# A change to a kernel

A Trainium2 kernel in raw Bass. Each change is traced through the code before it is run; then its result is given, and at the end why.

## The inputs

From the reference program:

~~~python
kernel_name = 'mk_cond_resid_d4_seqx_r4_b1aca9'
~~~

The reference program's inputs, by name, type and shape:

~~~text
x: float32 [64, 64, 256]
cond_8: float32 [64, 8]
L0_cond_skill_gate: float32 [8, 256, 1024]
L0_cond_skill_up: float32 [8, 256, 1024]
L0_cond_skill_down: float32 [8, 1024, 256]
L0_cond_shared_gate: float32 [256, 1024]
L0_cond_shared_up: float32 [256, 1024]
L0_cond_shared_down: float32 [1024, 256]
L1_cond_weight: float32 [8, 256, 256]
L1_cond_mask: float32 [256, 256]
L1_cond_bias: float32 [256]
L2_cond_W_base: float32 [256, 256]
L2_cond_b_base: float32 [256]
L2_cond_As: float32 [8, 16, 256]
L2_cond_Bs: float32 [8, 256, 16]
L3_cond_W_up: float32 [8, 512, 256]
L3_cond_b_up: float32 [8, 512]
L3_cond_W_gate: float32 [8, 512, 256]
L3_cond_b_gate: float32 [8, 512]
L3_cond_W_down: float32 [8, 256, 512]
L3_cond_b_down: float32 [8, 256]
~~~

## The kernel

This version passes the check below. Parts that the changes do not touch are left out, as marked.

~~~python
from contextlib import ExitStack
import concourse.bass as bass
from concourse import mybir
F32 = mybir.dt.float32
F32R = mybir.dt.float32r
I32 = mybir.dt.int32
ALU = mybir.AluOpType
ACT = mybir.ActivationFunctionType
AX = mybir.AxisListType
P = 128
NB, S, D = 64, 64, 256
E = 8
# ... lines 13 to 15 left out
NSH = NB // 2
NR0 = (2 * NB + E) // 2
FIRST = 4
EARLY = 16
LATE = NSH - EARLY
UE, UL = EARLY // 2, LATE // 2
NU = NSH // 2
TURNLESS = 2 * (EARLY - FIRST)
S0, S1 = EARLY, EARLY + NR0
# ... lines 25 to 27 left out
G3 = (NB + E) // 2
# ... lines 29 to 38 left out
NBIAS = 2 * I3 + D
BSLOTS = NBIAS // D
NGATHER = 8
# ... lines 42 to 45 left out
def build(nc, x, xT, cond, condT, w0, w1, mask, b1, w2, b2, w3, b3, out):
    mixes = nc.dram_tensor("mixes", (WPIECES, P, NU * P), F32, kind="Internal").ap()
    x3 = nc.dram_tensor("x3", (NB, S, D), F32, kind="Internal").ap()
    with ExitStack() as ctx:
        def sb(name, shape, dt=F32):
            return ctx.enter_context(nc.sbuf_tensor(name, shape, dt))
        def sem(name):
            return ctx.enter_context(nc.semaphore(name))
# ... lines 54 to 59 left out
        routing = sb("routing", [P, 1720])
# ... lines 61 to 102 left out
        iota_slot = rt[:, 0:SLOTS0]
        T1, T2, TW = (rt[:, 136 * k:136 * k + 136] for k in range(1, 4))
        T3 = rt[:, 544:616]
        small = rt[:, 616:900]
        tri, ones = rt[:, 900:964], rt[:, 964:1092]
        condt = rt[:, 1092:1100]
        passed = rt[:, 1100:1100 + 7 * NR0]
        ended = rt[:, 1600:1600 + NR0]
# ... lines 111 to 115 left out
        tab = [routing[0:1, 2 * NR0 + SLOTS * k:2 * NR0 + SLOTS * (k + 1)] for k in range(5)]
# ... lines 117 to 122 left out
        low_ps = [bank[7], bank[5]]
        turn2_ps = bank[5]
        up3_ps, gate3_ps, out3_ps = bank[0:2], bank[2:4], bank[6:8]
        turn3_ps, turnh_ps = bank[4], bank[5]
        first_in = [sem(f"first_in{i}") for i in range(6)]
# ... lines 128 to 134 stand in the diff
        mixed_in = [sem(f"mixed_in{k}") for k in range(2)]
        mixed_out = [sem(f"mixed_out{k}") for k in range(2)]
        spilled = [sem(f"spilled{k}") for k in range(NSTAGE)]
        zeros_made = sem("zeros_made")
        route_step = sem("route_step")
# ... lines 140 to 154 left out
        down_done, acc_done, add_step = sem("down_done"), sem("acc_done"), sem("add_step")
        cross_done, join_step, x1_done, t1_done = sem("cross_done"), sem("join_step"), sem("x1_done"), sem("t1_done")
        x1t_done, l1_done = sem("x1t_done"), sem("l1_done")
        z_done, kept_done, t2_done = sem("z_done"), sem("kept_done"), sem("t2_done")
# ... lines 159 to 161 left out
        x3_done, x3_stored = sem("x3_done"), sem("x3_stored")
        gathered_in = [sem(f"gathered_in{k}") for k in range(NGATHER)]
# ... lines 164 to 175 left out
        def _(sp):
            def load_x(g, p, slot=None):
                for j in range(2):
# ... lines 179 to 183 left out
                    sp.dma_start(dst, xT[bass.ds(b, 1)].rearrange("a p c s -> p (a c) s")).then_inc(xraw_in[p], 16)
# ... lines 185 to 189 left out
            def first_piece(i):
                sp.dma_start(first_raw[i], w0[0, :, i * PIECE:(i + 1) * PIECE]).then_inc(first_in[i], 16)
            def spill(n):
                for k in range(2):
                    sp.wait_ge(mixed_out[k], 2 * n + 2)
                sp.dma_start(mixes[n], staged[n % NSTAGE]).then_inc(spilled[n % NSTAGE], 16)
            def load_mix(u, buffer, after=None):
                if after is not None:
                    sp.wait_ge(l1_done, after)
                src = mixes.rearrange("q p (u n) -> u p q n", u=NU)[bass.ds(u, 1)].rearrange("a p q n -> p (a q) n")
                sp.dma_start(mats[buffer].rearrange("p (q n) -> p q n", q=WPIECES), src).then_inc(mix_in[buffer], 16)
            sp.dma_start(condt, cond).then_inc(cond_in, 16)
# ... lines 202 to 208 left out
            for e in range(E):
                sp.dma_start(y_rep[e::E, :], condT[e:e + 1, :].broadcast_to([P // E, NB])).then_inc(cond_rows_in, 16)
            sp.wait_ge(xl_done, 1)
            load_x(2, 0)
            home_x(1)
            sp.wait_ge(xl_done, 2)
# ... lines 215 to 219 left out
            def load_shared(g):
                sp.wait_ge(xl_done, g - 1)
                load_x(g, g % 2)
                home_x(g - 2)
            def load_skill(g, p):
                sp.wait_ge(xl_done, g - 1)
# ... lines 226 to 238 left out
            sp.wait_ge(tables_ready, 1)
# ... lines 240 to 245 left out
            for dst, src in ((b12, b1), (b2s, b2)):
                sp.dma_start(dst, src.rearrange("(a d) -> a d", a=1).broadcast_to([P, D])).then_inc(biases_in, 16)
# ... lines 248 to 253 left out
            def load_late(t):
                for k in range(2):
                    sp.wait_ge(xl_done, S1 + 2 * t + k - 1)
                    load_x(EARLY + 2 * t + k, k)
            def store_x3(n, u):
                sp.wait_ge(x3_done, 2 * n + 2)
                sp.dma_start(x3.rearrange("(u t j) s d -> u (j s) t d", t=2, j=2)[bass.ds(u, 1)]
                             .rearrange("a p t d -> p (a t) d"),
                             x3out.rearrange("p (t d) -> p t d", t=2)).then_inc(x3_stored, 16)
            load_late(0)
            load_late(1)
            sp.wait_ge(down_done, 2 * S1)
            load_mix(0, 0)
            load_mix(1, 1)
            load_late(2)
            load_mix(UE, 0, after=2)
            store_x3(0, 0)
            load_mix(2, 1, after=4)
            store_x3(1, 1)
            load_mix(UE + 1, 0, after=6)
            with sp.Fori(2, UL - 1) as k:
                load_late(k + 1)
                store_x3(2 * k - 2, UE - 2 + k)
# ... lines 277 to 301 stand in the diff
            def put(i, p):
                batches = [sp.value_load(dest3[0:1, bass.ds(2 * i + j, 1)], min_val=0, max_val=NB + SLOTS3 - 1)
                           for j in range(2)]
                sp.wait_ge(y_done, i + 1)
# ... lines 306 to 313 stand in the diff
                    gather(NGATHER * ring + q + NGATHER, q)
            for i in range((G3 - NGATHER) // NGATHER * NGATHER, G3):
                put(i, i % 2)
                if i + NGATHER < G3:
                    gather(i + NGATHER, i % NGATHER)
            for k in range(2):
                sp.wait_ge(out_done[k], 32 * (G3 // 2))
        @block.gpsimd
        def _(pool):
# ... lines 323 to 325 left out
            iota(iota_slot, [[1, SLOTS0]], 0, 0)
            iota(small[:, 0:E], [[1, E]], -E, 0)
            iota(small[:, 8:9], [[0, 1]], -NONE, 1)
# ... lines 329 to 332 left out
            pool.memset(ident[:, :], 0.0).then_inc(consts_made, 1)
            pool.wait_ge(consts_made, 1)
            pool.affine_select(out=tri, in_=tri, compare_op=ALU.is_gt, fill=0.0, base=0,
                               pattern=[[1, NB]], channel_multiplier=-1)
            pool.affine_select(out=ident[:, :], in_=ident[:, :], compare_op=ALU.not_equal, fill=1.0,
                               base=0, pattern=[[-1, P]], channel_multiplier=1).then_inc(consts_made, 1)
# ... lines 339 to 342 left out
            def split(k, at, done, first):
                hi, lo = Wh[:, at:at + PIECE], Wl[:, at:at + PIECE]
                pool.tensor_tensor(hi, raw[:, k, :], ones_like(PIECE), ALU.mult).then_inc(done, 1)
                pool.wait_ge(done, first + 1)
                pool.tensor_tensor(lo, raw[:, k, :], hi.bitcast(F32), ALU.subtract).then_inc(done, 1)
# ... lines 348 to 355 left out
            pool.tensor_tensor(y_diag, y_rep.unsqueeze(2).broadcast_to([P, NB, 4]),
                               diag.unsqueeze(1).broadcast_to([P, NB, 4]), ALU.mult).then_inc(y_step, 1)
            pool.wait_ge(y_step, 1)
            flat = acc[:, NB - 2, :]
            pool.tensor_tensor(yB, flat, ones_like(2 * P), ALU.mult).then_inc(y_step, 1)
# ... lines 361 to 367 left out
            for n in range(WPIECES):
                m, k = n // 2, n // 2 % 2
                if n % 2 == 0:
                    pool.wait_ge(raw_in[k], 16 * (m // 2) + 16)
                    pool.wait_ge(raw_in[2], 16 * m + 16)
                    pool.tensor_tensor(raw[:, k, :], raw[:, k, :], raw[:, 2, :], ALU.mult).then_inc(masked, 1)
# ... lines 374 to 389 left out
            def expert(turn, slot, this, after=None, end=None, stacks=False):
                if end is not None:
                    pool.wait_ge(down_done, end)
# ... lines 393 to 413 left out
            pool.memset(acc[:, NSH:NB + 1, :], 0.0).then_inc(zeros_made, 1)
            pool.wait_ge(down_done, 2 * EARLY)
# ... lines 416 to 420 left out
            expert(E - 1, 0, expert_at(chosen0, E - 1, E), 0,
                   end=pool.value_load(end0[0:1, E - 3:E - 2], min_val=2 * EARLY, max_val=2 * S1))
            expert(E, 1, 0, end=pool.value_load(end0[0:1, E - 2:E - 1], min_val=2 * EARLY, max_val=2 * S1))
            at_raw = [before[k] + 32 * (E + 1) for k in range(NRAW)]
            load(2, w2)
            pool.wait_ge(down_done, 2 * S1)
            pool.wait_ge(raw_in[2], at_raw[2] + 16)
            split(2, L2AT, l2_split, 0)
            def w3_piece(e, m):
                return w3[bass.ds(e, 1), :, m * PIECE:(m + 1) * PIECE].rearrange("a p n -> p (a n)")
            def expert3_in(turn, slot, this, after=None, end=None):
                if end is not None:
                    pool.wait_ge(down3_done, end)
                for m in range(3):
                    q = 3 * turn + m
                    pool.wait_ge(raw_in[q % 2], at_raw[q % 2] + 16 * (q // 2) + 16)
                    split(q % 2, slot * EXP3 + m * PIECE, split3, 2 * q)
                    if m == 0:
                        load(q % 2, w3_piece(this, 2))
                    elif after is not None:
                        load(q % 2, w3_piece(after, m - 1))
# ... lines 442 to 449 stand in the diff
                    after = chosen[(turn + 1) % 2] = expert_at(chosen3, turn + 1, E - 1)
                if turn == 2:
                    pool.wait_ge(lora_done, NSH)
                    pool.wait_ge(primed, 2)
                expert3_in(turn, (turn + 2) % 4, this, after, end=None if turn < 4 else
                           pool.value_load(end3[0:1, turn - 4:turn - 3], min_val=1, max_val=G3 + 1))
        @block.tensor
        def _(pe):
            def route_counts_():
                pe.wait_ge(consts_made, 2)
                pe.wait_ge(route_masks, 1)
                pe.wait_ge(hl_done, 3)
                both = small[:, 64:80]
                pe.matmul(turn_ps[0][0:NB, 0:16], tri, both, start=True, stop=True)
                pe.matmul(turn_ps[0][0:NB, 16:32], ones[:, 0:NB], both, start=True, stop=True).then_inc(route_counts, 1)
            def route_sums_():
                pe.wait_ge(route_slots, 1)
                pe.wait_ge(hl_done, 2 * FIRST - 1)
                colb = small[:, 8:9]
# ... lines 469 to 506 left out
            def down(g, p, h, e, n2, first=False):
# ... lines 508 to 516 left out
                if not isinstance(e, int):
# ... lines 518 to 525 left out
                    mm.then_inc(down_done, 1)
# ... lines 527 to 532 left out
                mm.then_inc(down_done, 1)
# ... lines 534 to 552 left out
            def down_shared(g, q, outs=out_ps, slot=0, out_free=acc_done, freed=None):
                n2 = 2 * g + q
                pe.wait_ge(hl_done, n2 + 1)
                if q == 0:
                    pe.wait_ge(out_free, g if freed is None else freed)
# ... lines 558 to 568 left out
                mm.then_inc(down_done, 1)
# ... lines 570 to 622 left out
            pe.wait_ge(consts_made, 2)
# ... lines 624 to 647 left out
            def down_late(k, q, first=False):
                if first:
                    down_shared(token(k), q, outs=pair_out_ps, slot=1, out_free=acc_done, freed=S1 - 1)
                else:
                    down_shared(token(k), q, outs=pair_out_ps, slot=1, out_free=x1_done, freed=2 * k + 1)
            def turn_x1(n, first=False):
                pe.wait_ge(x1_done, n + 1)
                if first:
                    pe.wait_ge(hl_done, 2 * S1 - 1)
                else:
                    pe.wait_ge(z_done, n)
                for c in range(4):
                    mm = pe.transpose(chunk(side_ps, c), chunk(x1, c), ident[:, :])
                mm.then_inc(t1_done, 1)
            def layer1(n, buffer):
                pe.wait_ge(x1t_done, n + 1)
                pe.wait_ge(mix_in[buffer], 8 * (n - buffer) + 16)
                for pair in range(2):
                    for c in range(DC):
                        m = mats[buffer][:, PIECE * c:PIECE * (c + 1)].rearrange("p (q b r) -> p b q r", q=8, b=4)
                        for j in range(2):
                            ps = side_ps[S * j:S * (j + 1), D * pair:D * (pair + 1)].rearrange("p (q r) -> p q r", q=8)
                            mm = pe.matmul(ps, x1t[:, 2 * pair + c, S * j:S * (j + 1)], m[:, 2 * pair + j],
                                           start=(pair == 0 and c == 0), stop=(c == DC - 1), skip_group_check=True)
                    mm.then_inc(l1_done, 1)
            def turn_x2(n, first=False):
                pe.wait_ge(z_done, n + 1)
                if first:
                    pe.wait_ge(hl_done, 2 * S1)
                else:
                    pe.wait_ge(x3_done, 2 * n)
                for pair in range(2):
                    for c in range(DC):
                        at = 2 * c + pair
                        mm = pe.transpose(chunk(turn2_ps, at), chunk(z, 2 * pair + c), ident[:, :])
                mm.then_inc(t2_done, 1)
            def base(n, first=False):
                pe.wait_ge(x2l_done, 2 * n + 2)
                if first:
                    pe.wait_ge(l2_split, 2)
                    pe.wait_ge(acc_done, S1)
# ... lines 689 to 698 left out
            def lora(n):
                at = L2AT + 3 * D
                for pair in range(2):
                    pe.wait_ge(rl_done, 2 * n + pair + 1)
                    rh, rl = (chunk(t, pair) for t in rsplit)
                    for r, w in ((rh, Wh), (rh, Wl), (rl, Wh)):
                        mm = pe.matmul(low_ps[pair][:, 0:D], r, w[:, at:at + D], start=False, stop=(r is rl),
                                       skip_group_check=True)
                    mm.then_inc(lora_done, 1)
# ... lines 708 to 711 left out
            last = load_expert(S1 - 1)
# ... lines 713 to 722 left out
            layer1(0, 0)
            down_late(0, 1)
            turn_x2(0, first=True)
            up_gate_late(1, 1, 0)
            base(0, first=True)
            def unit(k, xset, last=False):
                n = 2 * k - 1
                down_late(k - 1, 2)
                turn_ranks(n - 1)
                turn_x1(n)
                up_gate_late(k, xset, 1)
                lora(n - 1)
                layer1(n, 1)
                down_late(k - 1, 3)
                turn_x2(n)
                up_gate_late(k, xset, 2)
                base(n)
                down_late(k, 0)
                turn_ranks(n)
                turn_x1(n + 1)
                up_gate_late(k, xset, 3)
                lora(n)
# ... lines 745 to 751 stand in the diff
            with pe.Fori(1, UL // 2 - 1) as two:
                unit(2 * two, 0)
# ... lines 754 to 777 stand in the diff
                    mm = pe.transpose(chunk(turn3_ps, c), chunk(gathered[q], c), ident[:, :])
                mm.then_inc(t3_done, 1)
            def load_expert3(i):
                return pe.value_load(turn3[0:1, bass.ds(i, 1)], min_val=0, max_val=E - 1)
            def up_gate3(i, p, e):
                at = ((e + 2) % 4) * EXP3
                pe.wait_ge(x3l_done, i + 1)
                pe.wait_ge(split3, 6 * e + 4)
                for ps, k, pre, done in ((up3_ps[p], 0, up_pre, up3_done), (gate3_ps[p], 1, gate_pre, gate3_done)):
                    pe.wait_ge(pre, i + 1)
                    for c in range(DC):
                        wh, wl = weights(at + k * PIECE + c * 512, 512)
                        for x, w in ((x3h, wh), (x3h, wl), (x3l, wh)):
                            mm = pe.matmul(ps[:, :], chunk(x, c), w, start=False, stop=(c == 1 and x is x3l),
                                           skip_group_check=True)
                    mm.then_inc(done, 1)
# ... lines 794 to 800 left out
            def down3(i, p, e):
# ... lines 802 to 806 left out
                for c in range(4):
                    wh, wl = weights(at + c * D, D)
                    for h, w in ((h3h, wh), (h3h, wl), (h3l, wh)):
                        mm = pe.matmul(ps, chunk(h, c), w, start=False, stop=(c == 3 and h is h3l),
                                       skip_group_check=True)
                mm.then_inc(down3_done, 1)
            def step3(i, q, before=True, after=True, after2=True, first=False, e_before=None):
                p = q % 2
                if before:
                    down3(i - 1, 1 - p, e_before)
                if after:
                    e_after = load_expert3(i + 1)
                turn_h(i, first=first)
                if after:
                    up_gate3(i + 1, 1 - p, e_after)
                e_before = load_expert3(i)
                if after2:
# ... lines 824 to 831 stand in the diff
                e = step3(i, i, e_before=e)
            down3(3, 1, e)
            with pe.Fori(0, G3 // NGATHER - 1) as ring:
                for k in range(NGATHER):
                    i, q = NGATHER * ring + 4 + k, (4 + k) % NGATHER
                    e = step3(i, q, before=k > 0, e_before=e)
                down3(NGATHER * ring + 3 + NGATHER, 1, e)
            for i in range(G3 - NGATHER, G3):
                e = step3(i, i % NGATHER, before=i > G3 - NGATHER, after=i < G3 - 1, after2=i < G3 - 2, e_before=e)
            down3(G3 - 1, 1, e)
        @block.scalar
        def _(act):
            act.wait_ge(route_max, 1)
            act.activation(small[:, 32:40], condt, ACT.Exp, bias=small[:, 17:18],
                           accum_out=small[:, 18:19]).then_inc(route_exp, 1)
            act.activation(small[:, 283:284], condt[:, 0:1], ACT.Gelu_apprx_tanh)
            def split_x(g, p, free=None, xset=1):
                act.wait_ge(xraw_in[p], 16 * (g - p) + 32)
                if free is not None:
# ... lines 851 to 857 left out
            def hidden_hi(h, n2, first=False, skipped=0):
                act.wait_ge(turn_done, n2 + 1 - skipped)
                if not first:
                    act.wait_ge(down_done, n2 - 1)
                act.activation(hh[h], turn_ps[h][:, :], ACT.Copy).then_inc(hh_done, 1)
            def hidden_hi_shared(h, n2):
                act.wait_ge(hid_done, n2 + 1)
                act.wait_ge(down_done, n2 - 1)
# ... lines 866 to 942 left out
            def hi(arrived, count, dst, src, done, free=None, freed=None):
                act.wait_ge(arrived, count)
# ... lines 945 to 955 left out
            def cross_over(n, u, first=False):
                if first:
                    act.wait_ge(acc_done, S1)
                else:
                    act.wait_ge(z_done, n)
# ... lines 961 to 964 left out
            def x1_out(n):
                act.wait_ge(t1_done, n + 1)
                act.activation(X1[:, :], side_ps[:, :], ACT.Copy).then_inc(x1t_done, 1)
            def x2_hi(n):
                act.wait_ge(t2_done, n + 1)
                for c in range(DC):
                    op = act.activation(x2h[:, 2 * P * c:2 * P * (c + 1)], turn2_ps[:, 2 * P * c:2 * P * (c + 1)],
                                        ACT.Identity, bias=b1c[:, c:c + 1])
                op.then_inc(x2h_done, 1)
            def ranks_hi(n):
                for pair in range(2):
                    act.wait_ge(turnr_done, 2 * n + pair + 1)
                    act.activation(rsplit[0][:, P * pair:P * (pair + 1)], low_ps[pair][:, 3 * P:4 * P], ACT.Copy)\
                        .then_inc(rh_done, 1)
# ... lines 979 to 994 left out
            def unit(k, xset, last=False):
                n = 2 * k - 1
                ranks_hi(n - 1)
                x1_out(n)
# ... lines 999 to 1001 left out
                x2_hi(n)
                cross_over(n + 1, UE - 1 + k)
                if not last:
                    split_unit(k + 1, 1 - xset)
                gelu_late(k, 2)
                ranks_hi(n)
                x1_out(n + 1)
# ... lines 1009 to 1011 left out
                x2_hi(n + 1)
                cross_over(n + 2, NU - 1 if last else k + 1)
                if not last:
                    gelu_late(k + 1, 0)
            unit(1, 1)
            with act.Fori(1, UL // 2 - 1) as two:
                unit(2 * two, 0)
# ... lines 1019 to 1028 stand in the diff
                rows_ = acc[:, bass.ds(BSLOTS * e + part, slots), :].rearrange("p a d -> p (a d)")
                act.activation(ps[:, 0:slots * D], rows_, ACT.Copy).then_inc(done, 1)
            def up_bias(i, p, e, first=False):
                if not first:
                    act.wait_ge(silu_done, i - 1)
                bias_in_psum(e, up3_ps[p], 0, 2, up_pre)
# ... lines 1035 to 1048 left out
            def step3(i, p, before=True, after=True, after2=True, first=False, second=False):
                if before:
                    hi(turnh_done, i, h3h, turnh_ps[:, :], h3h_done,
                       *((None, None) if second else (down3_done, i)))
                silu(i, p, first=first)
                if after2:
                    e = bias_turn(i + 2)
                    up_bias(i + 2, p, e)
                if after:
                    hi(t3_done, i + 2, x3h, turn3_ps[:, 0:D], x3h_done, gate3_done, i + 1)
                if after2:
# ... lines 1060 to 1075 stand in the diff
            step3(G3 - 1, 1, after=False, after2=False)
            hi(turnh_done, G3, h3h, turnh_ps[:, :], h3h_done, down3_done, G3)
        @block.vector
        def _(dve):
            count = [0]
            def done(op):
                count[0] += 1
                op.then_inc(route_step, 1)
                dve.wait_ge(route_step, count[0])
            TT, TS, STT = dve.tensor_tensor, dve.tensor_scalar, dve.scalar_tensor_tensor
            eid = small[:, 0:E]
            colb = small[:, 8:9]
            def col(k):
                return small[:, k:k + 1]
            m1, i1, m2, i2, nm1, ssum, w1c, w2c, rc, pos1, pos2, pos3 = (
                col(k) for k in (16, 19, 20, 21, 17, 18, 22, 23, 24, 25, 26, 27))
            ex, junk = small[:, 32:40], small[:, 40:48]
            M1, M2 = small[:, 48:56], small[:, 56:64]
            both = small[:, 64:80].rearrange("b (a e) -> b a e", a=2)
            Mt, M3 = both[:, 0, :], both[:, 1, :]
            cond2 = small[:, 80:88]
            def first_of(values, top, index, mask):
                done(TS(junk, values, top, None, ALU.is_ge))
                done(TT(junk, junk, eid, ALU.mult))
                done(dve.tensor_reduce(index, junk, AX.X, ALU.min))
                done(TS(mask, eid, index, None, ALU.is_equal))
            def route_choose():
                dve.wait_ge(cond_in, 16)
                done(dve.tensor_reduce(m1, condt, AX.X, ALU.max))
                TS(nm1, m1, -1.0, None, ALU.mult).then_inc(route_max, 1)
                dve.wait_ge(consts_made, 2)
# ... lines 1107 to 1112 left out
            def blocks(k):
                return small[:, k:k + 16].rearrange("b (a e) -> b a e", a=2)
            def route_weights():
                dve.wait_ge(route_exp, 1)
                done(dve.reciprocal(rc, ssum))
                done(TS(ex, ex, rc, None, ALU.mult))
                for m, w in ((M1, w1c), (M2, w2c)):
                    done(TT(junk, ex, m, ALU.mult))
                    done(dve.tensor_reduce(w, junk, AX.X, ALU.add))
                done(TT(rc, w1c, w2c, ALU.add))
                done(dve.reciprocal(rc, rc))
                for w in (w1c, w2c):
                    done(TT(w, w, rc, ALU.mult))
                    done(TS(col(28), w, TOP_SCALE, None, ALU.mult))
                    done(STT(w, w, 1.0 - TOP_SCALE, col(28), ALU.mult, ALU.add))
            groups, sum1, sum2, ends, begins, places = (blocks(k) for k in (104, 120, 136, 152, 168, 184))
            present, turns = blocks(248), blocks(264)
            counts = small[:, 200:232]
            def running_sums(first, last):
                for a, b, k in ((first, sum1, 1), (sum1, sum2, 2), (sum2, last, 4)):
                    dve.tensor_copy(b[:, :, 0:k], a[:, :, 0:k])
                    done(TT(b[:, :, k:E], a[:, :, k:E], a[:, :, 0:E - k], ALU.add))
            def route_read_counts():
# ... lines 1136 to 1141 stand in the diff
                done(TS(ints, ints, 1, None, ALU.logical_shift_right))
# ... lines 1143 to 1148 stand in the diff
                    done(dve.tensor_reduce(pos, junk, AX.X, ALU.add))
                TS(T1, iota_slot, pos1, None, ALU.is_equal)
                TS(T3, iota_slot[:, 0:SLOTS3], pos3, None, ALU.is_equal)
                done(TS(T2, iota_slot, pos2, None, ALU.is_equal))
                done(TS(TW, T1, w1c, None, ALU.mult))
                done(STT(TW, T2, w2c, TW, ALU.mult, ALU.add))
                TT(T1, T1, T2, ALU.add).then_inc(route_slots, 1)
# ... lines 1156 to 1162 stand in the diff
                for a, n in ((0, NR0), (1, G3)):
                    done(TT(picks, by_turn(turns[:, a, :]), iota_slot[:, 0:E].unsqueeze(2).broadcast_to([NB, E, E]),
                            ALU.is_equal))
                    done(TT(picks, picks, by_turn(present[:, a, :]), ALU.mult))
                    done(TT(terms, picks, by_turn(eid), ALU.mult))
                    done(dve.tensor_reduce(begins[:, a, :], terms, AX.X, ALU.add))
                    done(TS(junk, ends[:, a, :], float(-n), None, ALU.add))
                    done(TT(terms, picks, by_turn(junk), ALU.mult))
                    done(dve.tensor_reduce(places[:, a, :], terms, AX.X, ALU.add))
                TS(chosen0[:, :], begins[0:1, 0, :], float(E + 1), float(E), ALU.add, ALU.min)
                TS(chosen3[:, :], begins[0:1, 1, :], float(E), float(E - 1), ALU.add, ALU.min)
# ... lines 1174 to 1190 stand in the diff
                dve.wait_ge(route_sums, 1)
                for j in range(2):
                    half = slice(S * j, S * (j + 1))
                    dve.tensor_copy(weight0[half, :], turn_ps[0][half, SLOTS + j:SLOTS + SLOTS0:2])
                TS(batch, turn_ps[0][0:1, 0:SLOTS], float(NONE), None, ALU.add).then_inc(route_read, 1)
            def route_sources():
                done(dve.tensor_copy(slot_row, iota_slot[0:1, 0:SLOTS3]))
                dve.wait_ge(route_read, 2)
                TS(source[:, :], batch, float(NB - 1), None, ALU.min)
                done(dve.tensor_copy(whole, batch))
            def route_parts():
                done(TS(odd, whole, 1, None, ALU.bitwise_and))
                done(TS(whole, whole, 1, None, ALU.logical_shift_right))
                for j in range(2):
                    op = TS(flag[:, j::2], odd[:, j::2], float(j), float(NSH), ALU.not_equal, ALU.mult)
                done(op)
                done(TT(part, whole, flag, ALU.add))
            def route_dests():
                done(TS(flag, batch, float(NONE), float(NB), ALU.is_ge, ALU.mult))
                done(TT(part, part, flag, ALU.add))
                TS(place[:, :], part, float(NONE), None, ALU.min)
# ... lines 1212 to 1214 left out
                TT(dest3[:, :], b3_, f3, ALU.add).then_inc(tables_ready, 1)
# ... lines 1216 to 1230 left out
            def split_x(g, p, xset=1):
                dve.wait_ge(xh_done, g + 1)
                TT(xl[xset][p], xraw[p], xh[xset][p].bitcast(F32), ALU.subtract).then_inc(xl_done, 1)
            def hidden(h, n2, turned=None):
# ... lines 1235 to 1240 left out
                TT(hid[h], up_ps[h][:, :], gl[h], ALU.mult).then_inc(hid_done, 1)
            def hidden_lo(h, n2):
                dve.wait_ge(hh_done, n2 + 1)
                TT(hl[h], turn_ps[h][:, :], hh[h].bitcast(F32), ALU.subtract).then_inc(hl_done, 1)
            def hidden_lo_shared(h, n2):
                dve.wait_ge(hh_done, n2 + 1)
                TT(hl[h], hid[h], hh[h].bitcast(F32), ALU.subtract).then_inc(hl_done, 1)
            def add_shared(g, p, pairs=False):
                dve.wait_ge(down_done, 2 * (g - p) + 4 if pairs else 2 * g + 2)
                dve.wait_ge(x_in_acc, 16 * (g - p) + 32)
                at = acc[:, bass.ds(g, 1), :].rearrange("p a d -> p (a d)")
                TT(at, out_ps[p][:, 0:D], at, ALU.add).then_inc(acc_done, 1)
# ... lines 1253 to 1286 left out
            def add(g, p):
                batches = [dve.value_load(place[0:1, bass.ds(2 * (g - S0) + j, 1)], min_val=0, max_val=NONE)
                           for j in range(2)]
                dve.wait_ge(down_done, 2 * g + 2)
# ... lines 1291 to 1319 left out
            def first_piece(n, i):
                dve.wait_ge(first_hi, n)
                TT(Wl[:, i * PIECE:(i + 1) * PIECE], first_raw[i], Wh[:, i * PIECE:(i + 1) * PIECE].bitcast(F32),
                   ALU.subtract).then_inc(first_ready, 1)
            route_choose()
            TS(diag_int, diag_int, 3, None, ALU.logical_shift_right).then_inc(diag_step, 1)
            dve.wait_ge(diag_step, 1)
            TS(diag_int, diag_int, 3, None, ALU.bitwise_and).then_inc(diag_step, 1)
            dve.wait_ge(diag_step, 2)
            TS(diag, diag_int, 0.0, None, ALU.is_equal).then_inc(diag_ready, 1)
# ... lines 1330 to 1353 left out
            dve.wait_ge(x_in_acc, 32 * NU)
# ... lines 1355 to 1362 left out
            def hidden_lo_late(k, q):
                hidden_lo_shared(q % 2, 2 * (S1 + 2 * k) + q)
# ... lines 1365 to 1369 left out
            def join(n, u, late=None):
                dve.wait_ge(cross_done, n + 1)
                op = TT(x1, x1, homes(u), ALU.add)
                if late is None:
                    op.then_inc(x1_done, 1)
                else:
                    op.then_inc(join_step, 1)
                    dve.wait_ge(join_step, late + 1)
                    dve.wait_ge(down_done, 2 * (S1 + 2 * late) + 4)
                    TT(x1, pair_ps[:, :], x1, ALU.add).then_inc(x1_done, 1)
            def mixed_x(n):
                dve.wait_ge(l1_done, 2 * n + 2)
                TT(z, side_ps[:, :], x1, ALU.add).then_inc(z_done, 1)
            def keep(n):
                dve.wait_ge(z_done, n + 1)
                TT(kept_both, z.rearrange("p (k d) -> p k d", k=2),
                   b12.unsqueeze(1).broadcast_to([P, 2, D]), ALU.add).then_inc(kept_done, 1)
            def x2_lo(n):
                dve.wait_ge(x2h_done, n + 1)
                for c in range(DC):
                    at = slice(2 * P * c, 2 * P * (c + 1))
                    STT(x2l[:, at], turn2_ps[:, at], b1c[:, c:c + 1], x2h[:, at].bitcast(F32),
                        ALU.add, ALU.subtract).then_inc(x2l_done, 1)
            def weigh(n, u):
                for pair in range(2):
# ... lines 1395 to 1397 left out
                    STT(ranks[pair].rearrange("p (e r) -> p e r", e=E),
                        low_ps[pair][:, D:D + E * R].rearrange("p (e r) -> p e r", e=E),
                        ALPHA / R, y, ALU.mult, ALU.mult).then_inc(ranks_done, 1)
            def ranks_lo(n):
                for pair in range(2):
                    dve.wait_ge(rh_done, 2 * n + pair + 1)
                    at = slice(P * pair, P * (pair + 1))
                    TT(rsplit[1][:, at], low_ps[pair][:, 3 * P:4 * P], rsplit[0][:, at].bitcast(F32),
                       ALU.subtract).then_inc(rl_done, 1)
            def finish(n, first=False):
                dve.wait_ge(kept_done, n + 1)
                if not first:
                    dve.wait_ge(x3_stored, 16 * n)
                for pair in range(2):
                    dve.wait_ge(lora_done, 2 * n + pair + 1)
                    at = slice(D * pair, D * (pair + 1))
                    TT(x3out[:, at], low_ps[pair][:, 0:D], kept[:, at], ALU.add).then_inc(x3_done, 1)
# ... lines 1415 to 1425 left out
            TT(b12, b12, b2s, ALU.add).then_inc(biases_added, 1)
# ... lines 1427 to 1431 left out
            hidden_lo_late(0, 2)
            join(1, 1)
            hidden_lo_late(0, 3)
            hidden_late(1, 0)
            def unit(k, xset, before, last=False, second=False):
# ... lines 1437 to 1439 left out
                hidden_lo_late(k, 0)
                hidden_late(k, 1)
                finish(n - 1, first=second)
# ... lines 1443 to 1445 left out
                join(n + 1, UE - 1 + k, late=k - 1)
                if not last:
                    split_unit(k + 1, 1 - xset)
                hidden_lo_late(k, 1)
                hidden_late(k, 2)
                weigh(n, k)
                ranks_lo(n)
                hidden_lo_late(k, 2)
# ... lines 1454 to 1465 stand in the diff
                unit(2 * two, 0, UE - 2 + 2 * two)
# ... lines 1467 to 1482 stand in the diff
                if not first:
                    dve.wait_ge(turnh_done, i)
                TT(hid3, gate3_ps[p][:, :], act3, ALU.mult).then_inc(hid3_done, 1)
            def finish3(i, q, first=False):
                dve.wait_ge(down3_done, i + 2)
                if not first:
                    dve.wait_ge(out_done[q % 2], 16 * (i - q % 2))
                TT(result[q % 2], out3_ps[q % 2][:, 0:D], gathered[q], ALU.add).then_inc(y_done, 1)
            def lo(i, dst, src, hi, hi_done, done_):
                dve.wait_ge(hi_done, i)
                TT(dst, src, hi.bitcast(F32), ALU.subtract).then_inc(done_, 1)
            def step3(i, q, before=True, after=True, first=False, early=False):
                if before:
                    lo(i, h3l, turnh_ps[:, :], h3h, h3h_done, h3l_done)
                hidden3(i, q % 2, first=first)
                if after:
                    lo(i + 2, x3l, turn3_ps[:, 0:D], x3h, x3h_done, x3l_done)
# ... lines 1500 to 1505 stand in the diff
            step3(3, 3)
            with dve.Fori(0, G3 // NGATHER - 1) as ring:
                for k in range(NGATHER):
                    step3(NGATHER * ring + 4 + k, (4 + k) % NGATHER)
            for i in range(G3 - NGATHER, G3):
                step3(i, i % NGATHER, after=i < G3 - 1)
            lo(G3, h3l, turnh_ps[:, :], h3h, h3h_done, h3l_done)
            finish3(G3 - 1, (G3 - 1) % NGATHER)
def kernel(x, cond_8, L0_cond_skill_gate, L0_cond_skill_up, L0_cond_skill_down, L0_cond_shared_gate,
# ... lines 1515 to 1542 left out
    b3 = np.concatenate([np.asarray(b) for b in (L3_cond_b_up, L3_cond_b_gate, L3_cond_b_down)], axis=1)
# ... lines 1544 to 1560 left out
~~~

## The check

Each version is built for the chip and then run in the instruction-level simulator with its race detector on. The run must end, and the outputs must be finite and agree with the reference within bounds. A version can fail by a data race, a semaphore race, a deadlock, NaN or inf, wrong values, a read of memory that it has not written, or a refusal by the build. The simulator fills memory that was never written with NaN and refuses most reads of bytes that still belong to an earlier tile.

## Change 1, to the kernel above

~~~diff
--- before.py
+++ after.py
@@ -128,7 +128,7 @@
         first_hi, first_ready = sem("first_hi"), sem("first_ready")
         x_in_acc = sem("x_in_acc")
         cond_in, cond_wide_in = sem("cond_in"), sem("cond_wide_in")
-        consts_made, bias3_in = sem("consts_made"), sem("bias3_in")
+        consts_made, bias3_in, bias3_last = sem("consts_made"), sem("bias3_in"), sem("bias3_last")
         cond_rows_in, y_step, y_ready = sem("cond_rows_in"), sem("y_step"), sem("y_ready")
         stack_hi, stack_lo = sem("stack_hi"), sem("stack_lo")
         masked, mix_in = sem("masked"), [sem(f"mix_in{k}") for k in range(2)]
@@ -277,25 +277,24 @@
                 load_mix(k + 1, 1, after=4 * k)
                 store_x3(2 * k - 1, k)
                 load_mix(UE + k, 0, after=4 * k + 2)
-            store_x3(2 * UL - 4, UE + UL - 3)
-            load_mix(NU - 1, 1, after=4 * UL - 4)
-            store_x3(2 * UL - 3, UL - 1)
-            def load_bias3(turns):
+            def load_bias3(turns, arrived):
                 for t in turns:
                     e = sp.value_load(chosen3[0:1, t:t + 1], min_val=0, max_val=E - 1)
                     sp.dma_start(acc[:, BSLOTS * t:BSLOTS * (t + 1), :].rearrange("p a d -> p (a d)"),
-                                 b3[bass.ds(e, 1)].broadcast_to([P, NBIAS])).then_inc(bias3_in, 16)
+                                 b3[bass.ds(e, 1)].broadcast_to([P, NBIAS])).then_inc(arrived, 16)
+            store_x3(2 * UL - 4, UE + UL - 3)
+            load_mix(NU - 1, 1, after=4 * UL - 4)
             sp.wait_ge(x1_done, NU - 2)
-            load_bias3(range(3))
+            load_bias3((0, 1, 2, 3, 4, 7), bias3_in)
+            sp.wait_ge(x1_done, NU - 1)
+            load_bias3((5,), bias3_in)
+            store_x3(2 * UL - 3, UL - 1)
             store_x3(2 * UL - 2, UE + UL - 2)
-            sp.wait_ge(x1_done, NU)
-            load_bias3(range(3, E))
-            store_x3(2 * UL - 1, UE + UL - 1)
-            def gather(i, q, after=False):
+            def gather(i, q, after=None):
                 batches = [sp.value_load(source[0:1, bass.ds(SLOTS0 + 2 * i + j, 1)], min_val=0, max_val=NB - 1)
                            for j in range(2)]
-                if after:
-                    sp.wait_ge(x3_stored, 16 * NU)
+                if after is not None:
+                    sp.wait_ge(x3_stored, 16 * after)
                 for j, b in enumerate(batches):
                     sp.dma_start(gathered[q][S * j:S * (j + 1), :], x3[bass.ds(b, 1)].rearrange("a s d -> (a s) d"))\
                         .then_inc(gathered_in[q], 16)
@@ -306,8 +305,14 @@
                 for j, b in enumerate(batches):
                     sp.dma_start(out[bass.ds(b, 1)].rearrange("a s d -> (a s) d"),
                                  result[p][S * j:S * (j + 1), :]).then_inc(out_done[p], 16)
-            for i in range(NGATHER):
-                gather(i, i, after=i == 0)
+            gather(0, 0, after=NU - 1)
+            gather(1, 1)
+            store_x3(2 * UL - 1, UE + UL - 1)
+            gather(2, 2, after=NU)
+            for i in range(3, NGATHER):
+                gather(i, i)
+            sp.wait_ge(x1_done, NU)
+            load_bias3((6,), bias3_last)
             with sp.Fori(0, (G3 - NGATHER) // NGATHER) as ring:
                 for q in range(NGATHER):
                     put(NGATHER * ring + q, q % 2)
@@ -442,8 +447,9 @@
             chosen = [expert_at(chosen3, t, E - 1) for t in range(2)]
             for m in range(2):
                 load(m, w3_piece(chosen[0], m))
+            pool.wait_ge(down_done, 2 * S1 + 2 * LATE - 2)
+            expert3_in(0, 2, chosen[0], chosen[1])
             pool.wait_ge(down_done, 2 * S1 + 2 * LATE)
-            expert3_in(0, 2, chosen[0], chosen[1])
             for turn in range(1, E):
                 this, after = chosen[turn % 2], None
                 if turn < E - 1:
@@ -745,7 +751,10 @@
                 layer1(n + 1, 0)
                 down_late(k, 1)
                 turn_x2(n + 1)
-                if not last:
+                if last:
+                    down_late(k, 2)
+                    down_late(k, 3)
+                else:
                     up_gate_late(k + 1, 1 - xset, 0)
                 base(n + 1)
             unit(1, 1)
@@ -754,24 +763,21 @@
                 unit(2 * two + 1, 1)
             unit(UL - 2, 0)
             unit(UL - 1, 1, last=True)
-            down_late(UL - 1, 2)
+            turn_x1(NU - 1)
             turn_ranks(NU - 2)
-            down_late(UL - 1, 3)
-            lora(NU - 2)
-            turn_x1(NU - 1)
-            layer1(NU - 1, 1)
-            turn_x2(NU - 1)
             pe.wait_ge(hid_done, 2 * S1 + 2 * LATE)
             for ps in (*up3_ps, *gate3_ps):
                 prime(ps[:, :])
             prime(out3_ps[0][:, 0:D]).then_inc(primed, 1)
+            lora(NU - 2)
+            layer1(NU - 1, 1)
+            turn_x2(NU - 1)
             base(NU - 1)
             turn_ranks(NU - 1)
-            lora(NU - 1)
             def turn_x3(i, q, first=False):
                 pe.wait_ge(gathered_in[q], 32 // NGATHER * (i - q) + 32)
                 if first:
-                    pe.wait_ge(x3_done, 2 * NU)
+                    pe.wait_ge(z_done, NU)
                 else:
                     pe.wait_ge(x3l_done, i)
                 for c in range(DC):
@@ -824,8 +830,10 @@
                     turn_x3(i + 2, (q + 2) % NGATHER)
                 return e_before
             turn_x3(0, 0, first=True)
+            lora(NU - 1)
+            up_gate3(0, 0, load_expert3(0))
+            pe.wait_ge(x3_done, 2 * NU)
             prime(out3_ps[1][:, 0:D]).then_inc(primed, 1)
-            up_gate3(0, 0, load_expert3(0))
             turn_x3(1, 1)
             e = step3(0, 0, before=False, first=True)
             for i in range(1, 4):
@@ -1019,10 +1027,8 @@
                 unit(2 * two + 1, 1)
             unit(UL - 2, 0)
             unit(UL - 1, 1, last=True)
+            x1_out(NU - 1)
             ranks_hi(NU - 2)
-            x1_out(NU - 1)
-            x2_hi(NU - 1)
-            ranks_hi(NU - 1)
             def bias_turn(i):
                 return act.value_load(turn3[0:1, bass.ds(i, 1)], min_val=0, max_val=E - 1)
             def bias_in_psum(e, ps, part, slots, done):
@@ -1060,16 +1066,21 @@
                     gate_bias(i + 2, p, e)
                 out_bias(i, p, first=first or second)
             act.wait_ge(primed, 1)
-            act.wait_ge(bias3_in, 16 * E)
+            act.wait_ge(bias3_in, 16 * (E - 1))
             for i in range(2):
                 e = bias_turn(i)
                 up_bias(i, i, e, first=True)
                 gate_bias(i, i, e, first=True)
+            x2_hi(NU - 1)
+            ranks_hi(NU - 1)
             hi(t3_done, 1, x3h, turn3_ps[:, 0:D], x3h_done)
             step3(0, 0, before=False, first=True)
             act.wait_ge(primed, 2)
             step3(1, 1, second=True)
-            with act.Fori(1, G3 // 2 - 1) as pair:
+            step3(2, 0)
+            step3(3, 1)
+            act.wait_ge(bias3_last, 16)
+            with act.Fori(2, G3 // 2 - 1) as pair:
                 step3(2 * pair, 0)
                 step3(2 * pair + 1, 1)
             step3(G3 - 2, 0, after2=False)
@@ -1136,6 +1147,13 @@
                 dve.wait_ge(route_counts, 1)
                 dve.tensor_copy(counts, turn_ps[0][0:NB, 0:32]).then_inc(route_read, 1)
                 dve.wait_ge(route_read, 1)
+            largest3, top3, index3, shift3, turns3 = small[:, 232:240], *(small[:, k:k + 1] for k in (240, 241, 242, 243))
+            def rotate3(values, period):
+                done(TT(junk, largest3, values, ALU.mult))
+                done(dve.tensor_reduce(shift3, junk, AX.X, ALU.add))
+                done(TS(values, values, shift3, None, ALU.subtract))
+                done(TS(junk, values, 0.0, None, ALU.is_lt))
+                done(STT(values, junk, period, values, ALU.mult, ALU.add))
             def route_places():
                 ints = small[:, 88:104].bitcast(I32)
                 done(TS(ints, counts[:, 16:32], 1.0, None, ALU.add))
@@ -1143,6 +1161,11 @@
                 done(dve.tensor_copy(groups, ints.rearrange("b (a e) -> b a e", a=2)))
                 running_sums(groups, ends)
                 done(TT(begins, ends, groups, ALU.subtract))
+                totals3 = counts[:, 24:32]
+                done(dve.tensor_reduce(top3, totals3, AX.X, ALU.max))
+                first_of(totals3, top3, index3, largest3)
+                rotate3(begins[:, 1, :], ends[:, 1, E - 1:E])
+                done(TT(ends[:, 1, :], begins[:, 1, :], groups[:, 1, :], ALU.add))
                 done(STT(places, begins, 2.0, counts[:, 0:16].rearrange("b (a e) -> b a e", a=2), ALU.mult, ALU.add))
                 for m, a, pos in ((M1, 0, pos1), (M2, 0, pos2), (M1, 1, pos3)):
                     done(TT(junk, places[:, a, :], m, ALU.mult))
@@ -1156,7 +1179,9 @@
             def route_turns():
                 done(TS(present, groups, 0.0, None, ALU.is_gt))
                 running_sums(present, turns)
+                done(dve.tensor_copy(turns3, turns[:, 1, E - 1:E]))
                 done(TT(turns, turns, present, ALU.subtract))
+                rotate3(turns[:, 1, :], turns3)
                 picks, terms = (passed[:, k:k + E * E].rearrange("b (t e) -> b t e", t=E) for k in (0, E * E))
                 def by_turn(t):
                     return t.unsqueeze(1).broadcast_to([NB, E, E])
@@ -1174,17 +1199,17 @@
                 TS(end0[:, :], places[0:1, 0, :], float(NR0 + EARLY), 2.0, ALU.add, ALU.mult)
                 done(TS(end3[:, :], places[0:1, 1, :], float(G3 + 1), None, ALU.add))
             def passed_groups(a):
-                n = (NR0, G3)[a]
-                return passed[:, 0:n * (E - 1)].rearrange("b (n k) -> b n k", n=n), n
+                n, k = ((NR0, E - 1), (G3, E))[a]
+                return passed[:, 0:n * k].rearrange("b (n k) -> b n k", n=n), n, k
             def route_passed(a):
-                v, n = passed_groups(a)
-                done(TT(v, iota_slot[:, 0:n].unsqueeze(2).broadcast_to([NB, n, E - 1]),
-                        ends[:, a, 0:E - 1].unsqueeze(1).broadcast_to([NB, n, E - 1]), ALU.is_ge))
-                done(TT(v, v, present[:, a, 0:E - 1].unsqueeze(1).broadcast_to([NB, n, E - 1]), ALU.mult))
+                v, n, k = passed_groups(a)
+                done(TT(v, iota_slot[:, 0:n].unsqueeze(2).broadcast_to([NB, n, k]),
+                        ends[:, a, 0:k].unsqueeze(1).broadcast_to([NB, n, k]), ALU.is_ge))
+                done(TT(v, v, present[:, a, 0:k].unsqueeze(1).broadcast_to([NB, n, k]), ALU.mult))
             def route_group_turns(a, turn_of):
-                v, n = passed_groups(a)
+                v, n, _ = passed_groups(a)
                 done(dve.tensor_reduce(ended[:, 0:n], v, AX.X, ALU.add))
-                done(dve.tensor_copy(turn_of[:, :], ended[0:1, 0:n]))
+                done(TS(turn_of[:, :], ended[0:1, 0:n], float(E - 1), None, ALU.min))
             batch, flag, part = (tab[k] for k in range(3))
             whole, odd = (tab[k].bitcast(I32) for k in (3, 4))
             def route_read_sums():
@@ -1454,12 +1479,13 @@
                 hidden_late(k, 3)
                 finish(n)
                 mixed_x(n + 1)
+                if last:
+                    hidden_lo_late(k, 3)
                 keep(n + 1)
                 x2_lo(n + 1)
                 if not last:
                     join(n + 2, k + 1)
-                hidden_lo_late(k, 3)
-                if not last:
+                    hidden_lo_late(k, 3)
                     hidden_late(k + 1, 0)
             unit(1, 1, 0, second=True)
             with dve.Fori(1, UL // 2 - 1) as two:
@@ -1467,16 +1493,15 @@
                 unit(2 * two + 1, 1, UE - 1 + 2 * two)
             unit(UL - 2, 0, NU - 4)
             unit(UL - 1, 1, NU - 3, last=True)
+            join(NU - 1, NU - 1, late=UL - 1)
             weigh(NU - 2, NU - 2)
             ranks_lo(NU - 2)
-            join(NU - 1, NU - 1, late=UL - 1)
             finish(NU - 2)
             mixed_x(NU - 1)
             keep(NU - 1)
             x2_lo(NU - 1)
             weigh(NU - 1, NU - 1)
             ranks_lo(NU - 1)
-            finish(NU - 1)
             def hidden3(i, p, first=False):
                 dve.wait_ge(silu_done, i + 1)
                 dve.wait_ge(gate3_done, i + 1)
@@ -1500,6 +1525,7 @@
                 if before:
                     finish3(i - 1, (q - 1) % NGATHER, first=early)
             lo(1, x3l, turn3_ps[:, 0:D], x3h, x3h_done, x3l_done)
+            finish(NU - 1)
             step3(0, 0, before=False, first=True)
             step3(1, 1, early=True)
             step3(2, 2, early=True)
~~~

### Trace

1. Hunks, in order.
 - Semaphores: `bias3_last` is added.
 - Sync queue: `load_bias3` takes a semaphore. Turns 0-4 and 7 load at `x1_done` 14, turn 5 at 15, turn 6 late. `gather` 0 and 1 move ahead of store 15.
 - Pool: `expert3_in(0, 2, ...)` starts two downs earlier.
 - PE: `down_late(k, 2)` and `(k, 3)` move into the last unit. The tail is reordered: primes go earlier, `turn_x3(0)` goes ahead of `lora(NU - 1)`, and its wait becomes `z_done`.
 - ACT: `x1_out` comes before `ranks_hi`, biases before `x2_hi(NU - 1)`; `step3(2)` and `step3(3)` are peeled.
 - DVE routing: `small[:, 232:244]`, `rotate3`, `passed` with E columns for layer 3, a min on the turns.
 - DVE tail: `hidden_lo_late(k, 3)`, `join` and `finish(NU - 1)` move.

2. Constants: NSH=32, LATE=16, UE=UL=8, NU=16, G3=36, S1=16+68=84. The bias copies use slots 0-1 of a row for up, so I3=512, NBIAS=1280 and BSLOTS=5. Turn t takes `acc` slots 5t to 5t+4.

3. Do bias loads overwrite live `acc`? The stores visit u = 0,1,8,2,9,3,10,4,11,5,12,6,13,7,14,15. The `(u t j)` layout and `flag`'s NSH, set where `odd` differs from j, put unit u at slots 2u, 2u+1 and 32+2u, 33+2u (the body of `homes` is left out).
 - At `x1_done` 14 only u=14 and 15 remain: slots 28-31 and 60-63. Turns 0-4 write 0-24 and turn 7 writes 35-39, all free.
 - At 15, turn 5 writes 25-29, and u=14 is consumed.
 - At 16, turn 6 writes 30-34, and u=15 is consumed.
 `join` reads `homes(u)` before the increment of `x1_done`, and it waits for `cross_done` first. The thresholds fit exactly.

4. Bias counts: seven loads give `bias3_in` 112, and ACT waits for 16*7. Turn 6 has its own semaphore. Before `act.wait_ge(bias3_last, 16)`, ACT uses groups up to 3+2=5. The largest expert has at least 8 of 64 batches, hence at least 4 groups, and is turn 0. Groups 4 and 5 are then turn 2 at most, all loaded.

5. Can gathers 0 and 1 read rows that store 15 has not written? Store 15 writes batches 60-63. Gathers 0 and 1 read slots 0-3, the first four members of turn 0. `tri` keeps entries with column above partition, so ranks ascend by batch. At least four members follow the fourth, so it is batch 59 at most. Stores 0-14 are covered by `sp.wait_ge(x3_stored, 16 * after)` at 240, with store 15 not yet issued, so no other increment can fill the count. Rows 60-63 cannot be touched by these two reads, and store 15 in flight beside them writes other rows.

6. Rotation. `rotate3(begins[:, 1, :], ends[:, 1, E - 1:E])` subtracts the largest's begin and adds the total to negatives. `ends` is rebuilt afterwards. For `turns`, the inclusive last value is saved in `turns3` before the subtraction, as the period. `first_of` uses the negative `eid`, so min picks one lowest index. Each op goes through `done`, which waits for completion, as the Trainium skill's VectorE page requires for a same-engine read after write. Columns 232-243 lie between `counts` (200-232) and `present` (248); any other user there is in unprinted lines. `passed` needs 36*8=288 of 476 columns.

7. Turns of padding groups: counting all E present experts may give 8, and the min makes it 7. With fewer present, padding gets the next turn. Its `chosen3` is min(0+8, 7), so expert 7's weights and biases are loaded; its end is G3+1, which the value-load bound allows. Finite, and padding results go to no kept batch, as before.

8. Pool: `down_done` 2*S1+30 leaves only downs (7,2) and (7,3). `up_gate_late(7, ..., 3)` precedes down (7,1) on PE, and matmuls complete in order, so no up or gate read remains. Slot 2 of layer 3 would be the first three pieces of layer 0's slot 1 (six pieces an expert, by the six `first_in`). With each half in gate, up, down order those are the first half's columns, which downs (7,2) and (7,3) do not read. The piece order is in left-out lines. Turn 1, in slot 3, still waits for all downs, which agrees with that order.

9. Last unit, deadlock? PE runs `turn_x2(14)`, down (7,2), down (7,3), `base(14)`. Down (7,3) needs `hidden_lo_late(7, 3)`, now after `mixed_x(14)`. That waits for `l1_done` 30, issued earlier on PE. ACT's hi for (7,3) must stand in the left-out lines before `x2_hi`, since nothing after the unit issues it; it waits for down (7,1), also earlier. `x2_lo(14)` follows, then `base(14)` proceeds.

10. Tail order. DVE `join(15)` needs `cross_over(15)` and the downs, all earlier. PE `turn_x1(15)` then `turn_ranks(14)` match ACT `x1_out(15)` then `ranks_hi(14)`. The primes wait for `hid_done` 2*S1+32, which frees banks 0-3; `turn_x1(15)` waited for `x1_done` 16, so `pair_ps` has been read. DVE `finish(14)` needs `lora(14)`, which stands before `layer1(15)`. It also needs store 13: issued after `x1_done` 15 and `x3_done` 28, both earlier. ACT waits for primes and biases, neither of which needs `x2_hi(15)`. No cycle appears.

11. Start of layer 3. `turn_x3(0)` writes bank 4 under `pe.wait_ge(z_done, NU)`, after `mixed_x(15)` has read `side_ps`. Its gather needs store 14 only. DVE `lo(1)` waits for ACT's `x3h`, which follows `ranks_hi(15)`; `turn_ranks(15)` precedes on PE. `lora(15)` writes banks 7 and 5, `finish(15)` reads them, and `pe.wait_ge(x3_done, 2 * NU)` precedes priming bank 7 and any `turn_h` in bank 5. ACT's `out_bias(1)` follows `primed` 2. `up_gate3(0)` uses banks 0 and 2, whose bits the primes set and no later start clears.

12. Gather 2 waits for 256; `turn_x3(2)` comes in `step3(0)`, after `x3_done` 32 on PE, so store 15 is free to go. Pool's turn 2 waits for `lora_done` 32 and `primed` 2, and both groups 0 and 1 are turn 0. ACT loop: 2, 3, then 4-33, then 34, 35: complete.

13. Do `gathered[0]`, `gathered[1]`, `x3h` or `act3` share bytes with `kept`, `rsplit` or `mats`, which now live beside them? The allocations are left out; nothing printed shows an overlap.

14. Forecast: every traced order closes. The riskiest access is gather 0 before store 15. It closes by the ascending ranks with the largest expert first and `gather(0, 0, after=NU - 1)`. What remains is unseen aliasing and the weight layout, either of which could show as a data race. A pass is expected.

Verdict before the run: it passes the check (chance of passing: 73 in 100).

### Result

The version passed the check. It also gave the right result on a Trainium2 chip.

## Why change 1 passed

A near version failed with a data race:

~~~text
RaceCondition: Single-core race (core 0)
WRITE(routing) without proper synchronization with prior op READ(routing) which is DVE instruction #104, but this WRITE is only synchronized with DVE instructions through #103.
Prior Instruction I-12482 : DVE TensorCopy wait:S[route_step]>=57 out=[dt.float32@routing_set+859:[[1720, 64], [1, 1]]] in=[dt.float32@routing_set+895:[[1720, 64], [1, 1]]] 
Current Instruction I-12483 : DVE TensorTensor out=[dt.float32@routing_set+880:[[1720, 64], [1, 16]]] in=[dt.float32@routing_set+880:[[1720, 64], [1, 16]], dt.float32@routing_set+864:[[1720, 64], [1, 16]]] op=AluOpType.subtract  update:S[route_step]++1
~~~

From that version to this one:

~~~diff
--- before.py
+++ after.py
@@ -1180,5 +1180,5 @@
                 done(TS(present, groups, 0.0, None, ALU.is_gt))
                 running_sums(present, turns)
-                dve.tensor_copy(turns3, turns[:, 1, E - 1:E])
+                done(dve.tensor_copy(turns3, turns[:, 1, E - 1:E]))
                 done(TT(turns, turns, present, ALU.subtract))
                 rotate3(turns[:, 1, :], turns3)
~~~

The forecast's riskiest access, gather 0 before the last store, is closed by `gather(0, 0, after=NU - 1)` with the largest expert first. The near version shows another place that could easily break: the rotation of layer 3's turns needs the inclusive last sum as its period, and the next instruction overwrites it.

`done(dve.tensor_copy(turns3, turns[:, 1, E - 1:E]))` keeps that right. `done` adds an increment of `route_step` and a DVE wait for it, so the read has completed before `done(TT(turns, turns, present, ALU.subtract))` starts.

The near version has the bare copy. The message's offsets match: output 859 is 616 + 243, `turns3`; input 895 is 616 + 264 + 15, the last element of `turns`. The subtract writes 16 columns from 880, so 895 is the last of them. It is synchronized only through #103, while the copy is #104.

The rule, that a later write on VectorE needs a completed-read edge to an earlier VectorE read of the same bytes, comes from the message. The VectorE page measures stale same-engine reads after writes and gives no measurement of this write after a read; the near version on a chip is not run.

The trace in hindsight. The forecast was right. Step 6 decided the place that the near version broke: it saw the period saved "before the subtraction" and that each op goes through `done`. It cited the read-after-write rule; the near version's pair is a write after a read, which the same wait orders. Steps 3, 4, 5 and 12 close the bias rows, the seven early bias loads and the early gathers with counts that hold on recounting.

Step 8's piece order, step 9's place for ACT's last hi, step 11's bank for `side_ps`, step 7's padding destinations and step 13's aliasing rest on left-out lines. The result settles those doubts for the tested inputs.

To carry over. When a change saves a value from a buffer that the next instruction on the same VectorE queue overwrites in place, check that a wait that covers the saving copy, or an explicit drain, stands between them, as the race detector does not accept queue order between them.
